# A change to a kernel

A Trainium2 kernel in raw Bass. Each change is traced through the code before it is run; then its result is given, and at the end why.

## The inputs

The reference program's inputs, by name, type and shape:

~~~text
x: float32 [4, 512, 512]
fside_BxSx1_0: float32 [4, 512, 1]
cond_2048: float32 [4, 512]
L1_cond_ada_w: float32 [512, 3072]
L1_cond_ada_b: float32 [3072]
L1_cond_qkv_w: float32 [512, 6144]
L1_cond_qkv_b: float32 [6144]
L1_cond_out_w: float32 [2048, 512]
L1_cond_out_b: float32 [512]
L1_cond_ffn_w1: float32 [512, 2048]
L1_cond_ffn_b1: float32 [2048]
L1_cond_ffn_w2: float32 [2048, 512]
L1_cond_ffn_b2: float32 [512]
~~~

## The kernel

This version passes the check below. Parts that the changes do not touch are left out, as marked.

~~~python
from contextlib import ExitStack
import numpy as np
import concourse.bass as bass
from concourse import mybir
F32 = mybir.dt.float32
F32R = mybir.dt.float32r
I32 = mybir.dt.int32
U16 = mybir.dt.uint16
BF16 = mybir.dt.bfloat16
F16 = mybir.dt.float16
ALU = mybir.AluOpType
ACT = mybir.ActivationFunctionType
AX = mybir.AxisListType
P = 128
B, T, D = 4, 512, 512
# ... lines 16 to 20 left out
C = D // P
NT = T // P
KC = F // P
HALF = 1024
QUAD = 4
# ... lines 26 to 34 left out
ROWS = (slice(0, T // 2), slice(T // 2, T))
# ... lines 36 to 40 left out
BANKS = {"out": (7, 4, 5, 6, 7), "mlp_out": (4, 5, 6, 7), "mlp_in": (4, 5, 6, 7, 0, 1, 2, 4, 5, 0, 1, 6, 7, 2, 0, 1)}
def mlp_in_users(bank, before=KC):
# ... lines 43 to 71 left out
def places():
    place = {}
    for q in range(QUAD):
# ... lines 75 to 121 left out
def first_splits(h):
    halves = [qk_half(h + 2)] if h + 2 < H else [unit_half(1, h + 2 - H)]
    if h in (3, 7):
        halves += [v_half(h // QUAD + 2, 0), v_half(h // QUAD + 2, 1)]
# ... lines 126 to 130 left out
def is_first(b):
    return isinstance(b, int) and b == 0
def block_kernel(nc, x, cond, weights, ada_w, cols, out):
    ctx = ExitStack()
    with ctx:
# ... lines 136 to 153 left out
        xT = new("xT", [P, 2, C, T], F32R)
# ... lines 155 to 169 left out
        v = at("v", [P, 2, 2, NT, QUAD * DH], F32R, v_at)
# ... lines 171 to 188 left out
        before = new("before", [P, P], F16)
# ... lines 190 to 228 left out
        gate_rows = nc.dram_tensor("gate_rows", (B * 2 * C, P), F32, kind="Internal").ap()
        by_rows = weights[unit_half(8, 0):unit_half(8, 0) + 8].rearrange("(u j) p n -> j p u n", j=2)
        bank = [ctx.enter_context(nc.psum_tensor(f"bank{i}", [P, 512], F32)) for i in range(8)]
# ... lines 232 to 243 left out
        q_done, k_done, v_done, pv_done = sem("q_done"), sem("k_done"), sem("v_done"), sem("pv_done")
# ... lines 245 to 251 left out
        zt_done, xt_full, xt_hi, xt_lo = sem("zt_done"), sem("xt_full"), sem("xt_hi"), sem("xt_lo")
# ... lines 253 to 279 left out
        def desk(k):
# ... lines 281 to 284 left out
            return xT[:, :, :, :].rearrange("p a c t -> p (a c t)")[:, at:at + 2 * HALF]\
# ... lines 286 to 291 left out
        def w_wait(eng, b, n):
            if is_first(b) and n in PRE:
                eng.wait_ge(w_in[PLACE[n]], 16 * (w_credit(PLACE[n]) + before_in_place(n, PRE) + 1))
            elif is_first(b):
# ... lines 296 to 299 left out
        def _(sp):
# ... lines 301 to 327 left out
            def load_v(b, q):
                for j in range(2):
                    if q:
                        load_split(b, v_half(q, j), v_done, b * H + QUAD * q)
                    else:
                        load_split(b, v_half(q, j), y2_half, b * OUT_HALVES - 1 + j)
            def load_qk(b, h):
                if h >= 2:
                    load_split(b, qk_half(h), k_done, b * H + (h - 1))
                else:
                    load_split(b, qk_half(h), y2_tile, b * OUT_TILES)
            def load_unit_half(b, u, half):
                n = unit_half(u, half)
                if u == 0:
                    load_split(b, n, v_done, b * H + H)
                elif u == 1:
                    load_split(b, n, k_done, b * H + (H - 1 + half))
# ... lines 345 to 372 left out
            def load_gate_row(b):
                wait_apart(sp, y_added, b + 1)
                rows = gate_rows.rearrange("(b k) p -> b (k p)", b=B)
                sp.dma_start(gate_row[:, :, :].rearrange("p k d -> p (k d)"), rows[b:b + 1].to_broadcast([P, 2 * D]))\
# ... lines 377 to 386 left out
            def first_sequence():
# ... lines 388 to 395 left out
                for n in PRE:
                    if n in (v_half(1, 0), v_half(1, 1)):
                        load_ahead(n, v_done, QUAD)
# ... lines 399 to 421 left out
            def sequence(b, last=False):
# ... lines 423 to 429 left out
                for h in range(2, H):
                    if h >= 3:
                        turn(b, h - 3)
                    if h % QUAD == 2 and h < 14:
                        load_v(b, h // QUAD + 1)
# ... lines 435 to 471 left out
        def _(pool):
# ... lines 473 to 493 left out
            def split_lo(k):
                region, half = PLACE[ORDER[k]]
                span = slice(half * HALF, (half + 1) * HALF)
# ... lines 497 to 506 left out
            def first_rows_lo(b):
                for c in range(C):
                    pool.wait_ge(xt_full, (b * LNS + 2) * C + (c + 1))
                    pool.wait_ge(xt_hi, (b * LNS + 2) * C + (c + 1))
                    nc.gpsimd.tensor_tensor(xT[:, 1, c, ROWS[0]], tmp[:, c, ROWS[0]],
                                            xT[:, 0, c, ROWS[0]].bitcast(F32), ALU.subtract).then_inc(xt_lo0, 1)
# ... lines 513 to 525 left out
            def finish_modulation():
# ... lines 527 to 532 left out
                for part in (1, 4):
                    nc.gpsimd.tensor_scalar(ada[:, part * C:(part + 1) * C, :], ada[:, part * C:(part + 1) * C, :],
# ... lines 535 to 583 left out
        def _(act_e):
# ... lines 585 to 612 left out
            def ln_hi(k, shift, scale1, rows=slice(0, T), root_at=None):
                for c in range(C):
# ... lines 615 to 617 left out
                    nc.scalar.activation(xT[:, 0, c, rows], bank[c][:, rows], ACT.Identity,
                                         bias=shift[:, c:c + 1], scale=scale1[:, c:c + 1]).then_inc(xt_hi, 1)
                    nc.scalar.activation(tmp[:, c, rows], bank[c][:, rows], ACT.Identity,
                                         bias=shift[:, c:c + 1], scale=scale1[:, c:c + 1]).then_inc(xt_full, 1)
            def split_hi(b, n, freed, count):
                if not is_first(b) or AT[n] < AHEAD:
# ... lines 624 to 632 left out
            def split_v(b, q, *halves_of_it):
                for j in halves_of_it or (0, 1):
                    if q:
                        split_hi(b, v_half(q, j), v_done, b * H + QUAD * q)
                    else:
                        split_hi(b, v_half(q, j), y2_half, b * OUT_HALVES - 1 + j)
            def split_qk(b, h):
                if h >= 2:
                    split_hi(b, qk_half(h), k_done, b * H + (h - 1))
                else:
                    split_hi(b, qk_half(h), y2_tile, b * OUT_TILES)
            def split_unit(b, u, *halves_of_it):
                for half in halves_of_it or (0, 1):
                    n = unit_half(u, half)
                    if u == 0:
                        split_hi(b, n, v_done, b * H + H)
                    elif u == 1:
                        split_hi(b, n, k_done, b * H + H)
                    elif u in (2, 3) and half == 0:
                        split_hi(b, n, pv_done, b * H + (H - 2 if u == 2 else H))
                    elif u < 6:
                        split_hi(b, n, y_done, b * Y_PIECES + (u - 1 if u < 5 else Y_PIECES))
                    elif u < 10:
                        split_hi(b, n, f_done, b * KC + 4 * (u - 5))
                    else:
                        split_hi(b, n, y2_half, b * OUT_HALVES + (2 * (u - 10) + half + 1))
            def v_part(b, idx):
                act_e.wait_ge(v_done, b * H + (idx + 1))
                if b and idx == 0:
                    act_e.wait_ge(y2_added, b * OUT_TILES)
                if idx == QUAD:
                    act_e.wait_ge(out_stored, b * 16 + STORE_CREDIT)
                if idx in (2 * QUAD, 3 * QUAD):
                    act_e.wait_ge(pv_done, b * H + idx - QUAD)
                bk = bank[4 + idx] if idx < 4 else bank[7]
                nc.scalar.mul(v[:, (idx // 4) % 2, 0, idx % 4, :], bk[:, :], V_DOWN).then_inc(v_hi, 1)
            def qk_part(b, h):
                act_e.wait_ge(q_done, b * H + (h + 1))
                nc.scalar.activation(qk[:, 0, 0, :], bank[4 if h else 1][:, :], ACT.Identity,
                                     bias=col("bq", h))\
                    .then_inc(q_hi, 1)
                act_e.wait_ge(k_done, b * H + (h + 1))
                nc.scalar.activation(qk[:, 1, 0, :], bank[5 if h else 2][:, :], ACT.Identity,
                                     bias=col("bk", h))\
                    .then_inc(k_hi, 1)
            def head(b, h, last):
                k = b * H + h
                for i in range(NT):
                    act_e.wait_ge(nbias_ready, b * (H * NT) + (h * NT + i + 1))
                    nc.scalar.activation(prob[:, i, :], bank[i][:, :], ACT.Exp, bias=nbias[:, i:i + 1],
                                         scale=SCALE, accum_out=rowsum[:, i:i + 1]).then_inc(exp_done, 1)
                if k:
                    for i in range(NT):
                        act_e.wait_ge(turned_in[i], 16 * k)
                for i in range(NT):
                    act_e.wait_ge(rinv_ready, k * PAIRS + i // 2 + 1)
                    nc.scalar.mul(halves_of(h)[:, i, 0, :], prob[:, i, :], rinv[:, i:i + 1]).then_inc(p16_hi, 1)
                if h + 1 < H:
                    qk_part(b, h + 1)
                if h + 2 < H:
                    split_qk(b, h + 2)
                else:
                    split_unit(b, 1, h - (H - 2))
                if FIRST_TOTAL <= h + 1 and not last:
                    topk_count(b + 1, h + 1 - FIRST_TOTAL)
                if h + QUAD < H:
                    v_part(b, h + QUAD)
                if h == 0 and not last:
                    topk_exp(b + 1)
                refill(b, h, 0)
                if h:
                    o_part(b, h - 1)
                refill(b, h, 1)
            def o_part(b, h):
                act_e.wait_ge(pv_done, b * H + (h + 1))
                nc.scalar.activation(act[:, 0, h, :], bank[6][:, :], ACT.Identity, bias=col("bv", h))\
                    .then_inc(o_hi, 1)
            def refill(b, h, half):
                if h in (3, 7):
                    split_v(b, h // QUAD + 2, half)
                elif h == 11:
                    split_unit(b, 0, half)
            def sequence(b, last=False):
                split_qk(b, 0)
                split_qk(b, 1)
                for idx in range(3):
                    v_part(b, idx)
                qk_part(b, 0)
                nc.scalar.activation(table[:, :], ident[:, 0:1], ACT.Exp)
                v_part(b, 3)
                for h in range(H):
                    head(b, h, last)
                def next_count(place):
                    step = SLOTS.get(place)
                    if not last and step is not None:
                        if step + 1 < STEPS:
                            topk_count(b + 1, step + 1)
                        else:
                            topk_sides(b + 1)
                split_unit(b, 2, 0)
                next_count(("out", 1, 2))
                next_count(("out", 1, 3))
                o_part(b, H - 1)
                split_unit(b, 2, 1)
                for r in range(4):
                    if r % 2 == 0:
                        split_unit(b, 3, r // 2)
                    next_count(("out", 2, r))
                split_unit(b, 4)
                ln_root(b * LNS + 2, 0, NT // 2)
                ln_hi(b * LNS + 2, ada2[:, C:2 * C], ada2[:, 2 * C:3 * C], ROWS[0], C - 1)
                split_unit(b, 5, 0)
                ln_hi(b * LNS + 3, ada2[:, C:2 * C], ada2[:, 2 * C:3 * C], ROWS[1])
                split_unit(b, 5, 1)
                for n in range(KC + GELU_LAG):
                    next_count(mlp_place(n))
                    f = n - GELU_LAG
                    if f < 0:
                        continue
                    act_e.wait_ge(f_done, b * KC + (f + 1))
                    if f >= 4:
                        act_e.wait_ge(h_lo, b * KC + (f - 3))
                    bk = bank[BANKS["mlp_in"][f]]
                    nc.scalar.activation(tmp[:, f % 4, :], bk[:, :], ACT.Gelu,
                                         bias=col("b1", f)).then_inc(g_done, 1)
                    nc.scalar.activation(act[:, 0, f, :], bk[:, :], ACT.Gelu,
                                         bias=col("b1", f)).then_inc(h_hi, 1)
                    if f % 4 == 3:
                        split_unit(b, 6 + f // 4, 0)
                    elif f % 4 == 1 and f > 4:
                        split_unit(b, 5 + f // 4, 1)
                for u in range(4):
                    for r in range(4):
                        if (u, r) == (0, 1):
                            split_unit(b, 9, 1)
                        if (u, r) == (0, 3):
                            split_unit(b, 10, 1)
                        if 4 * u + r >= GELU_LAG:
                            next_count(("mlp_out", u, r))
                        if (u, r) == (0, 2):
                            split_unit(b, 10, 0)
                        elif (u, r) == (1, 2):
                            split_unit(b, 11, 0)
                        elif (u, r) == (2, 0):
                            split_unit(b, 11, 1)
                            if not last:
                                ln_root(b * LNS + LNS + 1)
                        elif not last and (u, r) in ((2, 3), (3, 1)):
                            split_v(b + 1, 0, u - 2)
                if not last:
                    ln_hi(b * LNS + LNS + 1, ada1[:, 0:C], ada1[:, C:2 * C])
            act_e.dma_start(small[:, :], cols).then_inc(small_in, 16)
            act_e.dma_start(tb[:, :], cond[0:1, :].to_broadcast([P, T])).then_inc(tb_in, 16)
            act_e.wait_ge(consts_ready, CONSTS)
            nc.scalar.activation(table[:, :], ident[:, 0:1], ACT.Exp)
# ... lines 788 to 800 left out
            ln_hi(0, ada1[:, 0:C], ada1[:, C:2 * C], ROWS[0])
            ln_root(1, NT // 2, NT)
            ln_hi(1, ada1[:, 0:C], ada1[:, C:2 * C], ROWS[1])
# ... lines 804 to 808 left out
        def _(dve):
            V = nc.vector
# ... lines 811 to 849 left out
            def topk_keys(t, lo, hi):
                for i in range(lo, hi):
                    dve.wait_ge(diag_done, t * NT + i + 1)
                    part = keys[:, i * T:(i + 1) * T]
                    V.tensor_scalar(flip, part, 31, -(1 << 31), ALU.arith_shift_right, ALU.bitwise_or)
                    dve.drain()
                    V.tensor_tensor(part, part, flip, ALU.bitwise_xor)
# ... lines 857 to 900 left out
            def topk_mask(t):
                rank_ties(slice(0, NT * T))
                take_need(t)
                mark_kept(slice(0, NT * T))
                masked_rows(0, NT).then_inc(xm_ready, 1)
                dve.drain()
            def first_norm():
                first, second = slice(0, NT * T // 2), slice(NT * T // 2, NT * T)
                rank_ties(first)
                take_need(0)
                mark_kept(first)
# ... lines 912 to 918 left out
                modulate_lo(0, ROWS[0])
# ... lines 920 to 923 left out
                modulate_lo(1, ROWS[1])
# ... lines 925 to 927 left out
            def row_stats(src, part, lo, hi, tiles=range(NT)):
                for i in tiles:
                    V.bn_stats(stats[:, i, part, :], src[:, i, lo:hi])
# ... lines 931 to 933 left out
            def take_moments(lo, hi, parts):
                dve.drain()
                for i in range(lo, hi):
                    ins = V.bn_aggr(meanvar[:, i, :], stats[:, i, 0:parts, :].rearrange("p a s -> p (a s)"))
                ins.then_inc(var_ready, 1)
# ... lines 939 to 955 left out
            def modulate_lo(k, rows=slice(0, T), done=xt_lo):
                for c in range(C):
                    dve.wait_ge(xt_full, k * C + (c + 1))
                    dve.wait_ge(xt_hi, k * C + (c + 1))
                    V.tensor_tensor(xT[:, 1, c, rows], tmp[:, c, rows], xT[:, 0, c, rows].bitcast(F32),
                                    ALU.subtract).then_inc(done, 1)
            def v_part(b, idx):
                dve.wait_ge(v_hi, b * H + (idx + 1))
                bk = bank[4 + idx] if idx < 4 else bank[7]
                V.scalar_tensor_tensor(v[:, (idx // 4) % 2, 1, idx % 4, :], bk[:, :], V_DOWN,
                                       v[:, (idx // 4) % 2, 0, idx % 4, :].bitcast(F32), ALU.mult, ALU.subtract)\
                    .then_inc(v_lo, 1)
# ... lines 968 to 973 left out
                biased_lo(qk[:, 1, 1, :], bank[5 if h else 2][:, :], col("bk", h), qk[:, 1, 0, :]).then_inc(k_lo, 1)
            def topk_under_head(t, h):
                if h == 0:
                    topk_rowmax(t)
                elif h == 1:
                    scale_s(t)
                    topk_adj(t, 0, 2)
                elif h == 2:
                    topk_adj(t, 2, NT)
                    topk_keys(t, 0, 1)
                elif h == 3:
                    topk_keys(t, 1, 3)
                elif h == 4:
                    topk_keys(t, 3, NT)
                    start_level(t, 0)
                elif h >= FIRST_TOTAL:
                    count(t, h + 1 - FIRST_TOTAL)
            def head(b, h, last):
                k = b * H + h
                for i in range(NT):
                    dve.wait_ge(scores, b * (H * NT) + (h * NT + i + 1))
                    V.reduce_max(rowmax[:, i:i + 1], bank[i][:, :], AX.X)
                    dve.drain()
                    V.tensor_scalar(nbias[:, i:i + 1], rowmax[:, i:i + 1], -SCALE, None, ALU.mult)\
                        .then_inc(nbias_ready, 1)
                if FIRST_TOTAL <= h and not last:
                    topk_move(b + 1, h - FIRST_TOTAL)
                keys_first = is_first(b) and 0 < h < FIRST_TOTAL
                if keys_first:
                    topk_under_head(b + 1, h)
                for pair in range(PAIRS):
                    two = slice(2 * pair, 2 * pair + 2)
                    dve.wait_ge(exp_done, b * (H * NT) + h * NT + 2 * pair + 2)
                    for i in (2 * pair, 2 * pair + 1):
                        V.tensor_scalar(rowsum[:, i:i + 1], rowsum[:, i:i + 1], V_DOWN, None, ALU.mult)
                    dve.drain()
                    V.reciprocal(rinv[:, two], rowsum[:, two]).then_inc(rinv_ready, 1)
                dve.drain()
                for i in range(NT):
                    dve.wait_ge(p16_hi, k * NT + i + 1)
                    V.scalar_tensor_tensor(halves_of(h)[:, i, 1, :], prob[:, i, :], rinv[:, i:i + 1],
                                           halves_of(h)[:, i, 0, :], ALU.mult, ALU.subtract).then_inc(p16_lo, 1)
                if h + 1 < H:
                    qk_part(b, h + 1)
                dve.drain()
                if not last and not keys_first:
                    topk_under_head(b + 1, h)
                if h + QUAD < H:
                    v_part(b, h + QUAD)
                if h:
                    o_part(b, h - 1)
            def o_part(b, h):
                dve.wait_ge(o_hi, b * H + (h + 1))
                biased_lo(act[:, 1, h, :], bank[6][:, :], col("bv", h), act[:, 0, h, :]).then_inc(o_lo, 1)
            def gate(gated, u, bias, gates, bk, rows=slice(0, T)):
                V.tensor_scalar(yT[:, u, rows], bk[:, rows], col(bias, u), gates[:, u:u + 1],
                                ALU.add, ALU.mult).then_inc(gated, 1)
            def hidden_lo(b, f):
                dve.wait_ge(h_hi, b * KC + (f + 1))
                V.tensor_tensor(act[:, 1, f, :], tmp[:, f % 4, :], act[:, 0, f, :].bitcast(F32),
                                ALU.subtract).then_inc(h_lo, 1)
            def sequence(b, last=False):
                src = ada[:, 2 * C:6 * C, b] if isinstance(b, int) else \
                    ada[:, 2 * C:6 * C, bass.ds(b, 1)].rearrange("p c a -> p (c a)")
                V.tensor_copy(ada2[:, :], src)
                for idx in range(3):
                    v_part(b, idx)
                qk_part(b, 0)
                v_part(b, 3)
                for h in range(H):
                    head(b, h, last)
                def step_at(place):
                    if not last and place in SLOTS:
                        topk_step(b + 1, SLOTS[place])
                def attn_gate(u, half=0):
                    dve.wait_ge(y_done, b * Y_PIECES + (u + 1 + half))
                    gate(y_gated, u, "ob", ada2[:, 0:C], bank[BANKS["out"][u + half]],
                         ROWS[half] if u == C - 1 else slice(0, T))
                def mlp_finish(t):
                    bk = bank[BANKS["mlp_out"][t]]
                    dve.wait_ge(y2_tile, b * OUT_TILES + (t + 1))
                    V.tensor_tensor(bk[:, :], bk[:, :], gate_row[:, 0, :], ALU.mult)
                    dve.drain()
                    V.tensor_tensor(x2[:, t, :], x2[:, t, :], bk[:, :], ALU.add).then_inc(y2_added, 1)
                def add_gated_bias():
                    dve.wait_ge(row_in, b * 16 + 16)
                    for i in range(NT):
                        V.tensor_tensor(x2[:, i, :], x2[:, i, :], gate_row[:, 1, :], ALU.add)
                    dve.drain()
                def add_back(u, base, bk, lo=0, hi=NT):
                    part = slice(u * P, (u + 1) * P)
                    return V.tensor_tensor(x2[:, lo:hi, part], base[:, lo:hi, part],
                                           bank[bk][:, 0:(hi - lo) * P].rearrange("p (i j) -> p i j", i=hi - lo),
                                           ALU.add)
                def attn_add(u, half=0):
                    dve.wait_ge(y_back, b * Y_PIECES + (u + 1 + half))
                    if u < C - 1:
                        return add_back(u, xm, u)
                    return add_back(u, xm, BACK_LAST if half else u, half * NT // 2, (half + 1) * NT // 2)
                step_at(("out", 1, 2))
                step_at(("out", 1, 3))
                o_part(b, H - 1)
                if not last:
                    V.tensor_scalar(low[:, :], keys16[:, :, 0], UNIT, None, ALU.mult)
                attn_gate(0)
                attn_gate(1)
                for r in range(4):
                    step_at(("out", 2, r))
                    if r == 1:
                        attn_add(0)
                attn_gate(2)
                attn_add(1)
                attn_gate(3, 0)
                attn_add(2)
                attn_add(3, 0)
                dve.drain()
                row_stats(x2, 0, 0, D, range(0, NT // 2))
                normalise(b * LNS + 2, x2, 1, 0, NT // 2)
                attn_gate(3, 1)
                attn_add(3, 1).then_inc(y_added, 1)
                dve.drain()
                row_stats(x2, 0, 0, D, range(NT // 2, NT))
                take_moments(NT // 2, NT, 1)
                scale_rows(b * LNS + 3, x2, NT // 2, NT)
                modulate_lo(b * LNS + 3, ROWS[1])
                V.tensor_tensor(x2[:, :, :].rearrange("p i d -> p (i d)"),
                                x2[:, :, :].rearrange("p i d -> p (i d)"),
                                xm[:, :, :].rearrange("p i d -> p (i d)"), ALU.add)
                dve.drain()
                for n in range(KC + LOW_LAG):
                    step_at(mlp_place(n))
                    if n >= LOW_LAG:
                        hidden_lo(b, n - LOW_LAG)
                for u in range(4):
# ... lines 1108 to 1142 left out
        def _(pe):
            def mm3(dst, w_hi_ap, w_lo_ap, x_hi_ap, x_lo_ap, first, last):
                pe.matmul(dst, w_hi_ap, x_hi_ap, start=first, stop=False)
                pe.matmul(dst, w_hi_ap, x_lo_ap, start=False, stop=False)
                return pe.matmul(dst, w_lo_ap, x_hi_ap, start=False, stop=last)
# ... lines 1148 to 1152 left out
                pe.wait_ge(counted_v, t * STEPS + (step + 1))
                pe.wait_ge(counted_s, t * STEPS + (step + 1))
                if is_t0(t):
                    pe.matmul(total(step)[:, 0:1], big[:, :], cnt_v[:, :], start=False, stop=False)
                    pe.matmul(total(step)[:, 0:1], minus_half_big[:, :], cnt_s[:, :], start=False, stop=True)\
                        .then_inc(total_ready, 1)
                else:
                    pe.matmul(total(step)[:, 0:2], ones[:, :], counts[:, :], start=True, stop=True)\
                        .then_inc(total_ready, 1)
            def take_ranks(t):
                pe.wait_ge(ties_counted, t + 1)
                pe.wait_ge(signs_summed, t + 1)
                pe.matmul(bank[3][:, 0:1], minus_half[:, :], n_eq[:, :], start=True, stop=False)
                pe.matmul(bank[3][:, 0:1], before[:, :], n_eq[:, :], start=False, stop=False)
                pe.matmul(bank[3][:, 0:1], minus_half[:, :], sign_sum[:, :], start=False, stop=True)\
                    .then_inc(ranks_ready, 1)
            def transpose_z(k, tiles=range(NT), chunks=range(C)):
                for i in tiles:
                    pe.wait_ge(z_ready, k * NT + (i + 1))
                    for c in chunks:
                        ins = pe.transpose(bank[c][:, i * P:(i + 1) * P], z[:, i, c * P:(c + 1) * P], ident[:, :])
                        if i == tiles[-1]:
                            ins.then_inc(zt_done, 1)
            def v_mm(bk, m, c):
                part, rows = slice(c * T, (c + 1) * T), slice(m * P, (m + 1) * P)
                return mm3(bk[:, :], xT[:, 0, c, rows], xT[:, 1, c, rows], w[:, 0, 0, part], w[:, 0, 1, part],
                           c == 0, c == C - 1)
            def first_v_tiles(b):
                for c in range(C):
                    if c % 2 == 0:
                        w_wait(pe, b, v_half(0, c // 2))
                    part = slice(c * T, (c + 1) * T)
                    pe.wait_ge(xt_hi, (b * LNS + 1) * C + (c + 1))
                    for m in range(NT - 1):
                        x_hi = xT[:, 0, c, m * P:(m + 1) * P]
                        pe.matmul(bank[4 + m][:, :], x_hi, w[:, 0, 0, part], start=c == 0, stop=False)
                        pe.matmul(bank[4 + m][:, :], x_hi, w[:, 0, 1, part], start=False, stop=False)
                    pe.wait_ge(xt_lo, (2 * b + 1) * C + (c + 1))
                    for m in range(NT - 1):
                        ins = pe.matmul(bank[4 + m][:, :], xT[:, 1, c, m * P:(m + 1) * P], w[:, 0, 0, part],
                                        start=False, stop=c == C - 1)
                        if c == C - 1:
                            ins.then_inc(v_done, 1)
            def v_tiles_by_rows():
                for c in range(C):
                    if c % 2 == 0:
                        w_wait(pe, 0, v_half(0, c // 2))
                    part = slice(c * T, (c + 1) * T)
                    pe.wait_ge(xt_hi, c + 1)
                    for m in range(NT // 2):
                        x_hi = xT[:, 0, c, m * P:(m + 1) * P]
                        pe.matmul(bank[4 + m][:, :], x_hi, w[:, 0, 0, part], start=c == 0, stop=False)
                        pe.matmul(bank[4 + m][:, :], x_hi, w[:, 0, 1, part], start=False, stop=False)
                for c in range(C):
                    part = slice(c * T, (c + 1) * T)
                    pe.wait_ge(xt_lo, c + 1)
                    for m in range(NT // 2):
                        ins = pe.matmul(bank[4 + m][:, :], xT[:, 1, c, m * P:(m + 1) * P], w[:, 0, 0, part],
                                        start=False, stop=c == C - 1)
                        if c == C - 1:
                            ins.then_inc(v_done, 1)
                pe.wait_ge(xt_full, C)
# ... lines 1215 to 1225 stand in the diff
                    pe.wait_ge(v_lo, b * H + idx)
                for c in range(C):
                    if m == 0 and c % 2 == 0:
                        w_wait(pe, b, v_half(q, c // 2))
                    ins = v_mm(bank[7], m, c)
                ins.then_inc(v_done, 1)
            def first_qk(rows):
# ... lines 1233 to 1242 stand in the diff
                    bk = bank[(4 if h else 1) + which]
                    if h == 1:
                        pe.wait_ge(v_lo, b * H + (which + 1))
                    for c in range(C):
                        part = slice((h % 2) * HALF + c * 2 * P + which * P, (h % 2) * HALF + c * 2 * P + which * P + P)
                        ins = mm3(bk[:, :], w[:, 1, 0, part], w[:, 1, 1, part], xT[:, 0, c, :], xT[:, 1, c, :],
                                  c == 0, c == C - 1)
                    ins.then_inc(done, 1)
            def head(b, h, last):
                pe.wait_ge(q_lo, b * H + (h + 1))
                pe.wait_ge(k_lo, b * H + (h + 1))
                if h:
                    pe.wait_ge(exp_done, b * (H * NT) + h * NT)
                for i in range(NT):
                    rows = slice(i * P, (i + 1) * P)
                    mm3(bank[i][:, :], qk[:, 0, 0, rows], qk[:, 0, 1, rows], qk[:, 1, 0, :], qk[:, 1, 1, :],
                        True, True).then_inc(scores, 1)
                step = h - FIRST_TOTAL
                if 0 <= step < HEAD_STEPS and not last:
                    pe.wait_ge(o_lo, b * H + h)
                    take_total(b + 1, step)
                if h + 1 < H:
                    qk_proj(b, h + 1)
                if h + QUAD < H:
                    v_tile(b, h + QUAD)
                elif h < H - 1:
                    if h == H - QUAD:
                        pe.wait_ge(v_lo, b * H + H)
                    wide(b, "out", 0, 3 * (h + QUAD - H), 3 * (h + QUAD - H) + 3, y_done)
                else:
                    wide(b, "out", 0, 9, KC - 2, y_done)
                if h:
                    attend(b, h - 1, step if not last else -1)
            def attend(b, h, step):
                q, m = h // QUAD, h % QUAD
                if m == 0:
                    pe.wait_ge(v_lo, b * H + 4 * (q + 1))
                pe.wait_ge(o_lo, b * H + (h + 1))
                if 0 <= step < HEAD_STEPS:
                    pe.wait_ge(cand_ready, (b + 1) * (STEPS + 1) + (step + 2))
                pe.wait_ge(widened, (b * H + h + 1) * NT)
                for j in range(NT):
                    part = slice(m * P, (m + 1) * P)
                    ins = mm3(bank[6][:, :], v[:, q % 2, 0, j, part], v[:, q % 2, 1, j, part],
                              probT[:, 0, j, :], probT[:, 1, j, :], j == 0, j == NT - 1)
                ins.then_inc(pv_done, 1)
            def transpose_back(b, u, gated, back, tiles=range(NT), half=0):
                pe.wait_ge(gated, b * Y_PIECES + (u + 1 + half))
                for i in tiles:
                    bk, at = (BACK_LAST, i - NT // 2) if half else (u, i)
                    ins = pe.transpose(bank[bk][:, at * P:(at + 1) * P], yT[:, u, i * P:(i + 1) * P], ident[:, :])
                ins.then_inc(back, 1)
            def wide(b, phase, u, lo, hi, done, rows=slice(0, T), half=0):
                for kc in range(lo, hi):
                    if kc % 8 == 0:
                        w_wait(pe, b, unit_half(u, kc // 8))
                    if kc >= KC - 3:
                        pe.wait_ge(o_lo, b * H + (kc + 2))
                    part = slice(kc * P, (kc + 1) * P)
                    ins = mm3(bank[BANKS[phase][u + half]][:, rows], w[:, u % 2, 0, part], w[:, u % 2, 1, part],
                              act[:, 0, kc, rows], act[:, 1, kc, rows], kc == 0, kc == KC - 1)
                    if kc == KC - 1:
                        ins.then_inc(done, 1)
            def mlp_out(b, last):
                def out_mm(t, kc):
                    region, half = PLACE[unit_half(8 + kc // 4, kc % 4 // 2)]
                    rows = slice(t * P, (t + 1) * P)
                    parts = w[:, region, :, half * HALF:(half + 1) * HALF].rearrange("p a (u k n) -> p a u k n", u=C, k=2)
                    return mm3(bank[BANKS["mlp_out"][t]][:, :], act[:, 0, kc, rows], act[:, 1, kc, rows],
                               parts[:, 0, :, kc % 2, :], parts[:, 1, :, kc % 2, :], kc == 0, kc == KC - 1)
                for kc in range(0, KC - 4, 2):
                    w_wait(pe, b, unit_half(8 + kc // 4, kc % 4 // 2))
                    pe.wait_ge(h_lo, b * KC + (kc + 2))
                    for t in range(OUT_TILES):
# ... lines 1317 to 1319 left out
                        ins = out_mm(t, kc + 1)
                        if t == OUT_TILES - 1:
                            ins.then_inc(y2_half, 1)
# ... lines 1323 to 1327 left out
                for t in range(OUT_TILES):
                    for kc in range(KC - 4, KC):
                        ins = out_mm(t, kc)
                    ins.then_inc(y2_tile, 1)
                    between(b, ("mlp_out", 3, t), last)
            def between(b, place, last):
                if last:
                    return
                if place in SLOTS:
                    take_total(b + 1, SLOTS[place])
                if place == RANK_SLOT:
                    take_ranks(b + 1)
                if place == LN1_SLOT:
                    transpose_z(b * 2 + 2)
            def mlp_in(b, last):
                def mm_hi(f, c, rows):
                    part = slice(c * T + f * P, c * T + (f + 1) * P)
                    pe.matmul(bank[4 + f][:, rows], w[:, 0, 0, part], xT[:, 0, c, rows], start=c == 0, stop=False)
                    pe.matmul(bank[4 + f][:, rows], w[:, 0, 1, part], xT[:, 0, c, rows], start=False, stop=False)
                def mm_lo(f, c, rows):
                    part = slice(c * T + f * P, c * T + (f + 1) * P)
                    return pe.matmul(bank[4 + f][:, rows], w[:, 0, 0, part], xT[:, 1, c, rows], start=False,
                                     stop=c == C - 1)
                def mm(f, c, rows=slice(0, T)):
                    unit = 4 + f // 4
                    part = slice(c * T + (f % 4) * P, c * T + (f % 4 + 1) * P)
                    return mm3(bank[BANKS["mlp_in"][f]][:, rows], w[:, unit % 2, 0, part], w[:, unit % 2, 1, part],
                               xT[:, 0, c, rows], xT[:, 1, c, rows], c == 0, c == C - 1)
                for half in range(2):
                    for c in range(C):
                        if c % 2 == 0:
                            w_wait(pe, b, unit_half(4, c // 2))
                        if not half and c == C - 1:
                            pe.wait_ge(xt_full, (b * LNS + 2) * C + C - 1)
                            transpose_z(b * 2 + 1, range(NT // 2, NT), range(C - 1))
                        pe.wait_ge(xt_hi, (b * LNS + 2 + half) * C + (c + 1))
                        for f in range(4):
                            if not half and c == 0 and BANKS["mlp_in"][f] == BACK_LAST:
                                pe.wait_ge(y_added, b + 1)
                            mm_hi(f, c, ROWS[half])
                        if not half and c == C - 1:
                            pe.wait_ge(xt_full, (b * LNS + 2) * C + C)
                            transpose_z(b * 2 + 1, range(NT // 2, NT), range(C - 1, C))
                        if half:
                            pe.wait_ge(xt_lo, (2 * b + 2) * C + (c + 1))
                        else:
                            pe.wait_ge(xt_lo0, b * C + (c + 1))
                        for f in range(4):
                            ins = mm_lo(f, c, ROWS[half])
                            if half and c == C - 1:
                                ins.then_inc(f_done, 1)
                between(b, ("mlp_in", 0, 3), last)
                for f in range(4, KC):
                    if mlp_in_users(BANKS["mlp_in"][f], f):
                        pe.wait_ge(h_hi, b * KC + mlp_in_users(BANKS["mlp_in"][f], f))
                    for c in range(C):
                        if f % 4 == 0 and c % 2 == 0:
                            w_wait(pe, b, unit_half(4 + f // 4, c // 2))
                        ins = mm(f, c)
                    ins.then_inc(f_done, 1)
                    between(b, ("mlp_in", f // 4, f % 4), last)
            def sequence(b, first=False, last=False):
                if first:
                    v_tiles_by_rows()
# ... lines 1392 to 1402 stand in the diff
                    head(b, h, last)
                wide(b, "out", 1, 0, 6, y_done)
                pe.wait_ge(exp_done, b * (H * NT) + H * NT)
                between(b, ("out", 1, 2), last)
                wide(b, "out", 1, 6, 12, y_done)
                between(b, ("out", 1, 3), last)
                wide(b, "out", 1, 12, KC - 1, y_done)
                wide(b, "out", 0, KC - 2, KC - 1, y_done)
                attend(b, H - 1, -1)
                wide(b, "out", 2, 0, 3, y_done)
                wide(b, "out", 0, KC - 1, KC, y_done)
                wide(b, "out", 1, KC - 1, KC, y_done)
                parts = (3, 6, 10, 13, KC) if first else (3, 6, 8, 10, KC)
                ahead = 0 if first else 8
                for r in range(4):
                    wide(b, "out", 2, parts[r], parts[r + 1], y_done)
                    if r == 1:
                        wide(b, "out", 3, 0, ahead // 2, y_done, ROWS[0])
                    if r < 2:
                        transpose_back(b, r, y_gated, y_back)
                    between(b, ("out", 2, r), last)
                    if r == 1:
                        wide(b, "out", 3, ahead // 2, ahead, y_done, ROWS[0])
                wide(b, "out", 3, ahead, KC, y_done, ROWS[0])
                transpose_back(b, 2, y_gated, y_back)
                wide(b, "out", 3, 0, 2, y_done, ROWS[1], 1)
                transpose_back(b, 3, y_gated, y_back, range(0, NT // 2))
                wide(b, "out", 3, 2, KC, y_done, ROWS[1], 1)
                transpose_z(b * 2 + 1, range(0, NT // 2))
                transpose_back(b, 3, y_gated, y_back, range(NT // 2, NT), 1)
                mlp_in(b, last)
                mlp_out(b, last)
            pe.wait_ge(consts_ready, CONSTS)
            c0 = COLS["cond"][0]
            for step in range(STEPS):
                take_total(0, step)
                if step == ADA_STEP:
                    pe.wait_ge(small_in, 16)
                    pe.wait_ge(ada_in, 16 * C)
                if step >= ADA_STEP:
                    m = step - ADA_STEP
                    for c in range(C):
                        ins = pe.matmul(bank[0][:, m * B:(m + 1) * B], adaw[:, c, m * P:(m + 1) * P],
                                        small[:, c0 + c * B:c0 + (c + 1) * B], start=c == 0, stop=c == C - 1)
            ins.then_inc(ada_done, 1)
            take_ranks(0)
            pe.wait_ge(w_ready, 1)
            for i in range(27):
                pe.matmul(bank[7][:, :], w[:, 0, 0, 0:P], w[:, 0, 0, 0:T], start=True, stop=True)
            pe.wait_ge(gated_ready, 2)
            pe.transpose(bank[4][0:B * 2 * C, 0:P], gates[:, :, :, :].rearrange("p b k c -> p (b k c)"), ident[:, :])\
                .then_inc(gates_turned, 1)
            transpose_z(0, range(0, NT // 2))
            pe.wait_ge(gates_copied, 1)
            sequence(0, first=True)
            for b in range(1, B - 1):
                sequence(b)
            sequence(B - 1, last=True)
def _half_units(qkv_w, out_w, w1, w2):
    n = H * DH
    q = qkv_w.reshape(C, P, 3 * n)
    def pack(a):
        return a.transpose(1, 0, 2).reshape(P, -1)
    halves = np.empty((NHALF, P, HALF), qkv_w.dtype)
# ... lines 1467 to 1469 left out
    for g in range(H // QUAD):
        one = pack(q[:, :, 2 * n + g * QUAD * DH:2 * n + (g + 1) * QUAD * DH])
# ... lines 1472 to 1503 left out
~~~

## The check

Each version is built for the chip and then run in the instruction-level simulator with its race detector on. The run must end, and the outputs must be finite and agree with the reference within bounds. A version can fail by a data race, a semaphore race, a deadlock, NaN or inf, wrong values, a read of memory that it has not written, or a refusal by the build. The simulator fills memory that was never written with NaN and refuses most reads of bytes that still belong to an earlier tile.

## Change 1, to the kernel above

~~~diff
--- before.py
+++ after.py
@@ -1215,11 +1215,30 @@
                 w_wait(pe, 0, qk_half(0))
                 first_qk(ROWS[0])
                 transpose_z(0, range(NT // 2, NT))
+                rows = slice(NT // 2 * P, (NT // 2 + 1) * P)
                 for c in range(C):
+                    part = slice(c * T, (c + 1) * T)
                     pe.wait_ge(xt_hi, C + c + 1)
+                    x_hi = xT[:, 0, c, rows]
+                    pe.matmul(bank[6][:, :], x_hi, w[:, 0, 0, part], start=c == 0, stop=False)
+                    pe.matmul(bank[6][:, :], x_hi, w[:, 0, 1, part], start=False, stop=False)
+                    for which in range(2):
+                        part = slice(c * 2 * P + which * P, c * 2 * P + which * P + P)
+                        x_hi = xT[:, 0, c, ROWS[1]]
+                        pe.matmul(bank[1 + which][:, ROWS[1]], w[:, 1, 0, part], x_hi, start=c == 0, stop=False)
+                        pe.matmul(bank[1 + which][:, ROWS[1]], w[:, 1, 1, part], x_hi, start=False, stop=False)
+                for c in range(C):
                     pe.wait_ge(xt_lo, C + c + 1)
-                    ins = v_mm(bank[6], NT // 2, c)
-                ins.then_inc(v_done, 1)
+                    ins = pe.matmul(bank[6][:, :], xT[:, 1, c, rows], w[:, 0, 0, c * T:(c + 1) * T],
+                                    start=False, stop=c == C - 1)
+                    if c == C - 1:
+                        ins.then_inc(v_done, 1)
+                    for which, done in ((0, q_done), (1, k_done)):
+                        part = slice(c * 2 * P + which * P, c * 2 * P + which * P + P)
+                        ins = pe.matmul(bank[1 + which][:, ROWS[1]], w[:, 1, 0, part], xT[:, 1, c, ROWS[1]],
+                                        start=False, stop=c == C - 1)
+                        if c == C - 1:
+                            ins.then_inc(done, 1)
             def v_tile(b, idx):
                 q, m = idx // 4, idx % 4
                 if idx >= QUAD:
@@ -1233,10 +1252,8 @@
                 for which in range(2):
                     for c in range(C):
                         part = slice(c * 2 * P + which * P, c * 2 * P + which * P + P)
-                        ins = mm3(bank[1 + which][:, rows], w[:, 1, 0, part], w[:, 1, 1, part],
-                                  xT[:, 0, c, rows], xT[:, 1, c, rows], c == 0, c == C - 1)
-                    if rows == ROWS[1]:
-                        ins.then_inc((q_done, k_done)[which], 1)
+                        mm3(bank[1 + which][:, rows], w[:, 1, 0, part], w[:, 1, 1, part],
+                            xT[:, 0, c, rows], xT[:, 1, c, rows], c == 0, c == C - 1)
             def qk_proj(b, h):
                 w_wait(pe, b, qk_half(h))
                 for which, done in ((0, q_done), (1, k_done)):
@@ -1392,11 +1409,8 @@
                 else:
                     pe.wait_ge(y2_added, b * OUT_TILES - 1)
                     first_v_tiles(b)
-                if first:
-                    first_qk(ROWS[1])
-                else:
+                if not first:
                     qk_proj(b, 0)
-                if not first:
                     pe.wait_ge(y2_added, b * OUT_TILES)
                 v_tile(b, 3)
                 for h in range(H):
~~~

### Trace

1. Hunks in order.
 - Hunk 1 (end of `v_tiles_by_rows`): the loop calling `v_mm(bank[6], NT // 2, c)` becomes two loops. The first waits on `xt_hi` and issues products with the hi half of xT into `bank[6]`, `bank[1]` and `bank[2]`. The second waits on `xt_lo`, issues the lo products, and increments `v_done`, `q_done` and `k_done`.
 - Hunk 2 (`first_qk`): the increments for `rows == ROWS[1]` go.
 - Hunk 3 (`sequence`): `first_qk(ROWS[1])` goes; `qk_proj(b, 0)` and the `y2_added` wait stay for `not first`.

2. Sizes: P = 128, T = D = 512, so C = 4 and NT = 4. `ROWS[0]` is 0:256 and `ROWS[1]` is 256:512. `rows` in the new code is `slice(256, 384)`, which is tile m = 2, the same as `NT // 2` gave `v_mm`.

3. Do the products match the old ones? For v, the old `mm3` computed x_hi·w_hi, x_hi·w_lo, x_lo·w_hi. The new code issues x_hi with `w[:, 0, 0, part]` and `w[:, 0, 1, part]`, then `xT[:, 1, c, rows]` with `w[:, 0, 0, c * T:(c + 1) * T]`. These are the same three. For q and k, the old order was w_hi·x_hi, w_hi·x_lo, w_lo·x_hi; the new one has w_hi·x_hi, w_lo·x_hi, then w_hi·x_lo. Same sums, other order. `part` is reassigned inside the inner loop to the q/k slice, but the v products of that trip are already issued and the next trip sets it again. Operand shapes: stationary [128, 128], moving [128, 256], output [128, 256]. Legal.

4. Are the accumulation groups kept apart? Three groups are open at once, in banks 6, 1 and 2, one per bank. The Trainium skill's PSUM page says `first_mm` clears the written bits of the whole 2 KiB bank on the touched quadrants, but not the data. In bank 1 the `start` at c = 0 on columns 256:512 clears the bits of columns 0:256 too. That group was closed by `first_qk(ROWS[0])`, and nothing adds to those columns afterwards, so their data stays. No loss here.

5. Semaphore counts. `v_done`: m = 0 and m = 1 give 1 and 2, the new c = 3 trip gives 3, `v_tile(b, 3)` gives 4. `q_done` and `k_done` get one each at c = 3, as `first_qk(ROWS[1])` gave before. `qk_part(0, 0)` waits for `b * H + (h + 1)` = 1. Weight waits: `w_wait(pe, 0, qk_half(0))` stands before `first_qk(ROWS[0])`, and the v halves were awaited in the first loop. These counts agree.

6. What did banks 1 and 2 hold when the new loop starts? Just before it PE runs `transpose_z(0, range(NT // 2, NT))`. With tiles 2 and 3 and chunks 0..3, it writes `bank[c][:, i * P:(i + 1) * P]`, which is columns 256:512 of banks 0, 1, 2 and 3. This is the transposed z of the second row half.

7. Who reads it? ACT runs `ln_hi(1, ada1[:, 0:C], ada1[:, C:2 * C], ROWS[1])`. For each c it reads `bank[c][:, rows]` into `xT[:, 0, c, rows]` with `.then_inc(xt_hi, 1)`, then reads the same bank again into `tmp[:, c, rows]` with `.then_inc(xt_full, 1)`. So c = 0 reads bank 0 twice, c = 1 reads bank 1 twice, c = 2 bank 2 twice, c = 3 bank 3 twice.

8. Values of `xt_hi`. `ln_hi(0, ...)` on `ROWS[0]` takes it to 4. `ln_hi(1, ...)` takes it to 5 after bank 0 is read, 6 after the first read of bank 1, 7 after the first of bank 2, 8 after that of bank 3.

9. First trip of the new PE loop, c = 0: `pe.wait_ge(xt_hi, C + c + 1)` waits for 5. PE then writes `bank[6]`, which holds no z. Next comes `pe.matmul(bank[1 + which][:, ROWS[1]], w[:, 1, 0, part], x_hi, start=c == 0, stop=False)`: bank 1 columns 256:512, then bank 2 columns 256:512. Does anything else hold PE until ACT has read those columns? At 5, ACT has completed only the first read of bank 0. The reads of bank 1 need values 6 of `xt_hi` and 6 of `xt_full`; those of bank 2 need 7 and 7. PE's last `xt_full` wait was `pe.wait_ge(xt_full, C)`, value 4, before the transposes, and it covers only the `ROWS[0]` reads. No wait stands between the `xt_hi` wait at 5 and the writes.

10. Can unseen lines close it? The three lines cut from `ln_hi` run on ACT before its reads, and could only hold ACT back from reading; they cannot hold PE after value 5. PE's sequence is printed in full here. ACT's c = 0 second activation and c = 1 activations follow the increment to 5, so PE's writes to banks 1 and 2 are unordered against ACT's reads of the same bytes.

11. How did the old order avoid this? The removed loop waited `pe.wait_ge(xt_lo, C + c + 1)` for each c and wrote only `bank[6]`. DVE's `modulate_lo(1, ROWS[1])` waits `xt_full` at `k * C + (c + 1)`, up to 8, before it increments `xt_lo` to 8. So `first_qk(ROWS[1])`, issued after that, touched banks 1 and 2 only when all reads of z were complete. The change moves the writes ahead of that chain.

12. Middle and last trips: c = 1 waits for 6, when bank 1's second read (into `tmp`) and all of bank 2 may be outstanding, and accumulates into both. c = 3 waits for 8, when bank 2 has been read twice, but the damage precedes it. The second loop's `xt_lo` waits come too late for the first writes.

13. Consequences: the z chunks 1 and 2 that ACT reads may be q/k partial sums, so values would also be wrong. The PSUM page further says a TensorE write and a ScalarE read on one bank and quadrant at once is a collision. All waits remain satisfiable, since ACT's progress does not depend on these writes, so no deadlock arises from them.

14. Weighing: the missing order between PE's writes of `bank[1]`/`bank[2]` columns 256:512 and ACT's `ln_hi(1)` reads exists on every run and is met at the first trip, before any wrong output can be compared. The forecast is a data race on PSUM reported by the race detector.

Verdict before the run: it fails with a data race (chance of passing: 3 in 100).

### Result

The version failed with a data race.

~~~text
PsumBankConflict: PSUM bank conflict (core 0): PE WRITE(bank1) and the earlier Activation READ(bank1) both use PSUM bank 1, partitions 0-31, and nothing orders them: the earlier instruction is Activation instruction #57 and engine PE is only synchronized with Activation instructions through #55.
Prior Instruction I-3522 : ACT Activation wait:S[zt_done]>=6 out=[dt.float32r@xT_51_set+768:[[4096, 128], [1, 256]]] in=[dt.float32@bank1_set+256:[[512, 128], [1, 256]], dt.float32@ada1_82_set+1:[[8, 128], [1, 1]], dt.float32@ada1_82_set+5:[[8, 128], [1, 1]], 0] func=ActivationFunctionType.Identity  update:S[xt_hi]++1
Current Instruction I-11318 :  PE Matmult out=[dt.float32@bank1_set+256:[[512, 128], [1, 256]]] in=[dt.float32r@xT_51_set+256:[[4096, 128], [1, 256]], dt.float32r@w_53_set+4096:[[8192, 128], [1, 128]]] start_tensor_calc=True stop_tensor_calc=False tile_size=(128, 128) tile_position=(0, 0) 
~~~

## Trying a fix

Step 9 found this: PE's write is the c = 0 start product in `bank[1]`; Activation #57 is chunk 1's `xt_hi` read (768 = 512 + 256), and #55 is the counted chunk 0 read. Each bank's first write needs its `xt_full` count: 6, then 7.

~~~diff
--- before.py
+++ after.py
@@ -1225,4 +1225,6 @@
                     for which in range(2):
                         part = slice(c * 2 * P + which * P, c * 2 * P + which * P + P)
+                        if c == 0:
+                            pe.wait_ge(xt_full, C + which + 2)
                         x_hi = xT[:, 0, c, ROWS[1]]
                         pe.matmul(bank[1 + which][:, ROWS[1]], w[:, 1, 0, part], x_hi, start=c == 0, stop=False)
~~~

At c = 0 the waits are for 6 before bank 1 and 7 before bank 2, so both reads of each chunk are complete; bank 6 holds no z. The increments come from ACT after transposes PE has already issued, so no cycle appears. Hi products still precede the `xt_lo` waits. `k_done` still follows the last weight read in that half. A hidden fault in left-out lines is the remaining, small risk. Chance of passing: 93 in 100.

The patched version passed the check.

The run confirms that the two `xt_full` waits, at 6 and 7, order the writes to banks 1 and 2 after ACT's reads; the patched version was not run on a chip. This cures the fault and keeps the hi products ahead of the second-row `xt_lo` waits. `bank[6]`'s hi products for c = 1 and 2 now queue behind the wait at 7. No other printed place needs the same mend.

## Why change 1 failed

The deciding rule, in the error message and the Trainium skill's PSUM page, is that two engines on one bank and quadrant need ordering, whichever bytes they use. `xt_hi` at 5 vouches for the input chunk, not for the banks being written. Before the change, the `xt_lo` waits up to 8 carried `xt_full` at 8. A chip could be harmed too (not run): a collision can return wrong data, and even without one the write can replace z before ACT reads it.

The trace in hindsight. The forecast was right, and steps 9 and 11 decided it: one found the unordered pair, the other the protection that the change removed. Step 10 deals with three left-out lines of `ln_hi` and needs no more of them than that they run on ACT. The operand shapes in step 3 hold for q and k; the moving operand and the output of the v products are 512 wide, which is also legal. The overwritten z of step 13 is the same missing order, not a separate fault, and the patched version closes it. The failing run stopped at bank 1, so it showed neither the pairs on bank 2 nor wrong values.

To carry over. When matmuls are moved up to an earlier semaphore value, check for each destination bank, not only each input, that a wait before the write covers the earlier accesses of other engines to that bank and quadrant; here the input chunk was ready while banks 1 and 2 still held unread transposes.
